# Per-slot completion semaphores for the transposed-weight ring in the cross-attention stage

A Trainium2 kernel in raw Bass, reviewed for correctness before it was run.

## The reference

~~~python
import numpy as np
import jax
import jax.numpy as jnp
def _softmax(x, axis=-1):
    return jax.nn.softmax(x, axis=axis)
def _gelu(x):
    return jax.nn.gelu(x, approximate=True)
def _silu(x):
    return jax.nn.silu(x)
def _sigmoid(x):
    return jax.nn.sigmoid(x)
def _layernorm(x, axis=-1, eps=1e-05):
    m = jnp.mean(x, axis=axis, keepdims=True)
    v = jnp.var(x, axis=axis, keepdims=True)
    return (x - m) / jnp.sqrt(v + eps)
def _scatter_add(tgt, idx, src, axis=0):
    return tgt.at[idx].add(src)
def _segment_sum(src, seg, n):
    return jax.ops.segment_sum(src, seg, n)
kernel_name = 'mk_decoder_postln_d1_seqx_r8_f8f59e'
def setup_inputs(seed: int=0):
    np.random.seed(seed)
    _w = jnp.asarray
    def _rec_inputs():
        import jax
        import jax.numpy as jnp
        _rk = jax.random.key(seed)
        x = 0.0002279 + 0.9999 * jax.random.normal(jax.random.fold_in(_rk, 1), (16, 100, 128), jnp.float32)
        _lenS = 100 - jax.random.randint(jax.random.fold_in(_rk, 7), (16,), 0, max(1, 100 // 4) + 1, jnp.int32)
        _lenS2 = 1444 - jax.random.randint(jax.random.fold_in(_rk, 8), (16,), 0, max(1, 1444 // 4) + 1, jnp.int32)
        _ctx_1024P = jax.random.normal(jax.random.fold_in(_rk, 11), (16, 16, 128), jnp.float32)
        _ctx_1024c = jax.random.dirichlet(jax.random.fold_in(_rk, 511), 0.3 * jnp.ones((16,), jnp.float32), (16, 1444))
        _ctx_1024t = jnp.einsum('bsk,bkd->bsd', _ctx_1024c, _ctx_1024P)
        _ctx_1024t = _ctx_1024t * jax.lax.rsqrt(jnp.mean(jnp.square(_ctx_1024t)) + 1e-12) * 0.953939
        ctx_1024 = -0.000392918 + 0.999932 * (_ctx_1024t + 0.3 * jax.random.normal(jax.random.fold_in(_rk, 611), (16, 1444, 128), jnp.float32))
        fside_Bx16_0 = 0.119436 + 0.907674 * jax.random.normal(jax.random.fold_in(_rk, 12), (16, 16), jnp.float32)
        return (x, ctx_1024, fside_Bx16_0)
    x, ctx_1024, fside_Bx16_0 = _rec_inputs()
    def _L0_attn_setup():
        import jax, jax.numpy as jnp
        import numpy as np
        EPS = 1e-06
        LN3 = 1.0986122886681098
        ROPE_BASE = 10000.0
        def exact_rmsnorm(x, g):
            ms = jnp.mean(jnp.square(x), axis=-1, keepdims=True)
            return x * jax.lax.rsqrt(ms + EPS) * g
        def ternary_rope(t):
            S, D = (t.shape[-2], t.shape[-1])
            half = D // 2
            inv_freq = 1.0 / ROPE_BASE ** (jnp.arange(half, dtype=jnp.float32) / half)
            ang = jnp.arange(S, dtype=jnp.float32)[:, None] * inv_freq[None, :]
            cos = jnp.round(jnp.cos(ang))
            sin = jnp.round(jnp.sin(ang))
            cos = jnp.concatenate([cos, cos], axis=-1)
            sin = jnp.concatenate([sin, sin], axis=-1)
            rot = jnp.concatenate([-t[..., half:], t[..., :half]], axis=-1)
            return t * cos + rot * sin
        def ternary_softmax(x, axis=-1):
            return jax.nn.softmax(x * LN3, axis=axis)
        key = jax.random.key(seed)
        ks = jax.random.split(key, 6)
        B, S, D = (4, 512, 128)
        x = jax.random.normal(ks[0], (B, S, D), dtype=jnp.float32)
        g_norm = jnp.ones((D,), dtype=jnp.float32)
        w_qkv = jax.random.normal(ks[1], (D, 3 * D), dtype=jnp.float32) * 0.02
        b_qkv = jnp.zeros((3 * D,), dtype=jnp.float32)
        w_proj = jax.random.normal(ks[2], (D, D), dtype=jnp.float32) * 0.02
        b_proj = jnp.zeros((D,), dtype=jnp.float32)
        return {'x': x, 'g_norm': g_norm, 'w_qkv': w_qkv, 'b_qkv': b_qkv, 'w_proj': w_proj, 'b_proj': b_proj}
    _L0_attn_all = _L0_attn_setup()
    _L0_attn_in = {k: v for k, v in _L0_attn_all.items() if k in ('g_norm', 'w_qkv', 'b_qkv', 'w_proj', 'b_proj')}
    del _L0_attn_all
    def _L0_xattn_setup():
        import jax, jax.numpy as jnp
        import numpy as np
        DIM = 128
        HEADS = 16
        DIM_HEAD = 64
        INNER = HEADS * DIM_HEAD
        EPS = 1e-05
        def layernorm(x, w, b):
            mu = jnp.mean(x, axis=-1, keepdims=True)
            var = jnp.mean(jnp.square(x - mu), axis=-1, keepdims=True)
            return (x - mu) * jax.lax.rsqrt(var + EPS) * w + b
        key = jax.random.key(seed)
        ks = jax.random.split(key, 9)
        b, n1, n2 = (4, 512, 32)
        x = jax.random.normal(ks[0], (b, n1, DIM), dtype=jnp.float32)
        latents = jax.random.normal(ks[1], (b, n2, DIM), dtype=jnp.float32)
        shift = jax.random.normal(ks[2], (b, HEADS), dtype=jnp.float32)
        scale = jax.random.normal(ks[3], (b, HEADS), dtype=jnp.float32)
        s = 1.0 / np.sqrt(DIM)
        Wq = jax.random.normal(ks[4], (DIM, INNER), dtype=jnp.float32) * s
        Wkv = jax.random.normal(ks[5], (DIM, 2 * INNER), dtype=jnp.float32) * s
        Wout = jax.random.normal(ks[6], (INNER, DIM), dtype=jnp.float32) * (1.0 / np.sqrt(INNER))
        ln1_w = jnp.ones((DIM,), jnp.float32)
        ln1_b = jnp.zeros((DIM,), jnp.float32)
        ln2_w = jnp.ones((DIM,), jnp.float32)
        ln2_b = jnp.zeros((DIM,), jnp.float32)
        return {'x': x, 'latents': latents, 'shift': shift, 'scale': scale, 'ln1_w': ln1_w, 'ln1_b': ln1_b, 'ln2_w': ln2_w, 'ln2_b': ln2_b, 'Wq': Wq, 'Wkv': Wkv, 'Wout': Wout}
    _L0_xattn_all = _L0_xattn_setup()
    _L0_xattn_in = {k: v for k, v in _L0_xattn_all.items() if k in ('ln1_w', 'ln1_b', 'ln2_w', 'ln2_b', 'Wq', 'Wkv', 'Wout')}
    del _L0_xattn_all
    def _L0_ffn_setup():
        import jax, jax.numpy as jnp
        import numpy as np
        H = 8
        KD = 128
        TOPK = 8
        NUM_KEYS = 32
        N_EXPERTS = NUM_KEYS * NUM_KEYS
        N_DIM = 128
        BN_EPS = 1e-05
        def gelu_new(x):
            c = jnp.sqrt(jnp.asarray(2.0 / jnp.pi, x.dtype))
            return 0.5 * x * (1.0 + jnp.tanh(c * (x + 0.044715 * x * x * x)))
        key = jax.random.key(seed)
        ks = jax.random.split(key, 5)
        b, s = (2, 128)
        x = jax.random.normal(ks[0], (b, s, N_DIM), dtype=jnp.float32)
        w_q = jax.random.normal(ks[1], (N_DIM, 2 * H * KD), dtype=jnp.float32) * 0.02
        bn_gamma = jnp.ones((2 * H * KD,), dtype=jnp.float32)
        bn_beta = jnp.zeros((2 * H * KD,), dtype=jnp.float32)
        keys = jax.random.normal(ks[2], (H, NUM_KEYS, 2, KD), dtype=jnp.float32) * 0.02
        down_embed = jax.random.normal(ks[3], (N_EXPERTS, N_DIM), dtype=jnp.float32) * 0.02
        up_embed = jax.random.normal(ks[4], (N_EXPERTS, N_DIM), dtype=jnp.float32) * 0.02
        return {'x': x, 'w_q': w_q, 'bn_gamma': bn_gamma, 'bn_beta': bn_beta, 'keys': keys, 'down_embed': down_embed, 'up_embed': up_embed}
    _L0_ffn_all = _L0_ffn_setup()
    _L0_ffn_in = {k: v for k, v in _L0_ffn_all.items() if k in ('w_q', 'bn_gamma', 'bn_beta', 'keys', 'down_embed', 'up_embed')}
    del _L0_ffn_all
    return {'x': x, 'ctx_1024': ctx_1024, 'fside_Bx16_0': fside_Bx16_0, 'L0_attn_g_norm': _L0_attn_in['g_norm'], 'L0_attn_w_qkv': _L0_attn_in['w_qkv'], 'L0_attn_b_qkv': _L0_attn_in['b_qkv'], 'L0_attn_w_proj': _L0_attn_in['w_proj'], 'L0_attn_b_proj': _L0_attn_in['b_proj'], 'L0_xattn_ln1_w': _L0_xattn_in['ln1_w'], 'L0_xattn_ln1_b': _L0_xattn_in['ln1_b'], 'L0_xattn_ln2_w': _L0_xattn_in['ln2_w'], 'L0_xattn_ln2_b': _L0_xattn_in['ln2_b'], 'L0_xattn_Wq': _L0_xattn_in['Wq'], 'L0_xattn_Wkv': _L0_xattn_in['Wkv'], 'L0_xattn_Wout': _L0_xattn_in['Wout'], 'L0_ffn_w_q': _L0_ffn_in['w_q'], 'L0_ffn_bn_gamma': _L0_ffn_in['bn_gamma'], 'L0_ffn_bn_beta': _L0_ffn_in['bn_beta'], 'L0_ffn_keys': _L0_ffn_in['keys'], 'L0_ffn_down_embed': _L0_ffn_in['down_embed'], 'L0_ffn_up_embed': _L0_ffn_in['up_embed']}
def reference(x, ctx_1024, fside_Bx16_0, L0_attn_g_norm, L0_attn_w_qkv, L0_attn_b_qkv, L0_attn_w_proj, L0_attn_b_proj, L0_xattn_ln1_w, L0_xattn_ln1_b, L0_xattn_ln2_w, L0_xattn_ln2_b, L0_xattn_Wq, L0_xattn_Wkv, L0_xattn_Wout, L0_ffn_w_q, L0_ffn_bn_gamma, L0_ffn_bn_beta, L0_ffn_keys, L0_ffn_down_embed, L0_ffn_up_embed):
    import jax
    import jax.numpy as jnp
    def _L0_attn_ref(x, g_norm, w_qkv, b_qkv, w_proj, b_proj):
        import jax, jax.numpy as jnp
        import numpy as np
        EPS = 1e-06
        LN3 = 1.0986122886681098
        ROPE_BASE = 10000.0
        def exact_rmsnorm(x, g):
            ms = jnp.mean(jnp.square(x), axis=-1, keepdims=True)
            return x * jax.lax.rsqrt(ms + EPS) * g
        def ternary_rope(t):
            S, D = (t.shape[-2], t.shape[-1])
            half = D // 2
            inv_freq = 1.0 / ROPE_BASE ** (jnp.arange(half, dtype=jnp.float32) / half)
            ang = jnp.arange(S, dtype=jnp.float32)[:, None] * inv_freq[None, :]
            cos = jnp.round(jnp.cos(ang))
            sin = jnp.round(jnp.sin(ang))
            cos = jnp.concatenate([cos, cos], axis=-1)
            sin = jnp.concatenate([sin, sin], axis=-1)
            rot = jnp.concatenate([-t[..., half:], t[..., :half]], axis=-1)
            return t * cos + rot * sin
        def ternary_softmax(x, axis=-1):
            return jax.nn.softmax(x * LN3, axis=axis)
        D = x.shape[-1]
        scale = 1.0 / jnp.sqrt(jnp.float32(D))
        residual = x
        h = exact_rmsnorm(x, g_norm)
        qkv = h @ w_qkv + b_qkv
        q, k, v = jnp.split(qkv, 3, axis=-1)
        q = ternary_rope(q)
        k = ternary_rope(k)
        scores = jnp.einsum('bsd,btd->bst', q, k) * scale
        attn = ternary_softmax(scores, axis=-1)
        o = jnp.einsum('bst,btd->bsd', attn, v)
        return o @ w_proj + b_proj + residual
    def _L0_xattn_ref(x, latents, shift, scale, ln1_w, ln1_b, ln2_w, ln2_b, Wq, Wkv, Wout):
        import jax, jax.numpy as jnp
        import numpy as np
        DIM = 128
        HEADS = 16
        DIM_HEAD = 64
        INNER = HEADS * DIM_HEAD
        EPS = 1e-05
        def layernorm(x, w, b):
            mu = jnp.mean(x, axis=-1, keepdims=True)
            var = jnp.mean(jnp.square(x - mu), axis=-1, keepdims=True)
            return (x - mu) * jax.lax.rsqrt(var + EPS) * w + b
        b = x.shape[0]
        xn = layernorm(x, ln1_w, ln1_b)
        ln = layernorm(latents, ln2_w, ln2_b)
        q = ln @ Wq
        kv = xn @ Wkv
        k, v = jnp.split(kv, 2, axis=-1)
        q = q.reshape(b, -1, HEADS, DIM_HEAD)
        k = k.reshape(b, -1, HEADS, DIM_HEAD)
        v = v.reshape(b, -1, HEADS, DIM_HEAD)
        q = q * (1.0 + scale[:, None, :, None]) + shift[:, None, :, None]
        attn_scale = DIM_HEAD ** (-0.5)
        qk = jnp.einsum('bihd,bjhd->bhij', q.astype(jnp.float32), k.astype(jnp.float32)) * attn_scale
        attn = jax.nn.softmax(qk, axis=-1).astype(v.dtype)
        out = jnp.einsum('bhij,bjhd->bihd', attn, v)
        out = out.reshape(b, -1, INNER)
        return out @ Wout
    def _L0_ffn_ref(x, w_q, bn_gamma, bn_beta, keys, down_embed, up_embed):
        import jax, jax.numpy as jnp
        import numpy as np
        H = 8
        KD = 128
        TOPK = 8
        NUM_KEYS = 32
        N_EXPERTS = NUM_KEYS * NUM_KEYS
        N_DIM = 128
        BN_EPS = 1e-05
        def gelu_new(x):
            c = jnp.sqrt(jnp.asarray(2.0 / jnp.pi, x.dtype))
            return 0.5 * x * (1.0 + jnp.tanh(c * (x + 0.044715 * x * x * x)))
        b, n, d = x.shape
        q = jnp.einsum('bnd,de->bne', x, w_q)
        mean = jnp.mean(q, axis=(0, 1))
        var = jnp.var(q, axis=(0, 1))
        q = (q - mean) * jax.lax.rsqrt(var + BN_EPS) * bn_gamma + bn_beta
        q = q.reshape(b, n, 2, H, KD).transpose(2, 0, 1, 3, 4)
        sim = jnp.einsum('pbnhd,hkpd->pbnhk', q, keys)
        sx, ix = jax.lax.top_k(sim[0], TOPK)
        sy, iy = jax.lax.top_k(sim[1], TOPK)
        all_scores = (sx[..., :, None] + sy[..., None, :]).reshape(b, n, H, TOPK * TOPK)
        all_indices = (ix[..., :, None] * NUM_KEYS + iy[..., None, :]).reshape(b, n, H, TOPK * TOPK)
        scores, pk = jax.lax.top_k(all_scores, TOPK)
        indices = jnp.take_along_axis(all_indices, pk, axis=-1)
        wd = down_embed[indices]
        wu = up_embed[indices]
        h = jnp.einsum('bnd,bnhkd->bnhk', x, wd)
        h = gelu_new(h)
        h = jax.nn.softmax(scores, axis=-1) * h
        out = jnp.einsum('bnhk,bnhkd->bnd', h, wu)
        return out
    x = _layernorm(x + _L0_attn_ref(x, L0_attn_g_norm, L0_attn_w_qkv, L0_attn_b_qkv, L0_attn_w_proj, L0_attn_b_proj), axis=-1)
    x = _layernorm(x + _L0_xattn_ref(ctx_1024, x, fside_Bx16_0, fside_Bx16_0, L0_xattn_ln1_w, L0_xattn_ln1_b, L0_xattn_ln2_w, L0_xattn_ln2_b, L0_xattn_Wq, L0_xattn_Wkv, L0_xattn_Wout), axis=-1)
    x = _layernorm(x + _L0_ffn_ref(x, L0_ffn_w_q, L0_ffn_bn_gamma, L0_ffn_bn_beta, L0_ffn_keys, L0_ffn_down_embed, L0_ffn_up_embed), axis=-1)
    return x
_drawn_inputs = setup_inputs
def setup_inputs(seed=0):
    import zlib
    import numpy as np
    out = dict(_drawn_inputs(seed))
    spreads = {'L0_attn_g_norm': (1.0, 0.6),
     'L0_attn_b_qkv': (0.0, 0.767),
     'L0_attn_b_proj': (0.0, 0.1),
     'L0_xattn_ln1_w': (1.0, 0.2),
     'L0_xattn_ln1_b': (0.0, 0.1),
     'L0_xattn_ln2_w': (1.0, 0.2),
     'L0_xattn_ln2_b': (0.0, 0.314),
     'L0_ffn_bn_gamma': (1.0, 0.6),
     'L0_ffn_bn_beta': (0.0, 0.8)}
    factors = {'L0_attn_w_qkv': 8.0,
     'L0_attn_w_proj': 4.821,
     'L0_ffn_w_q': 8.0,
     'L0_ffn_keys': 8.0,
     'L0_ffn_down_embed': 8.0,
     'L0_ffn_up_embed': 8.0}
    for name, (base, spread) in spreads.items():
        noise = np.random.default_rng([zlib.crc32(name.encode()), seed]).standard_normal(out[name].shape)
        drawn = base * np.exp(spread * noise) if base else spread * noise
        out[name] = jnp.asarray(drawn.astype(out[name].dtype))
    for name, factor in factors.items():
        out[name] = (out[name] * factor).astype(out[name].dtype)
    return out
~~~

## The kernel before

This version failed with a semaphore race:

~~~text
SemaphoreRace: Activation (I-2050) waits for semaphore $178 pT_ld >= 16, which can be met by SP (I-755) (incremented it to 16) and also by SP (I-757) (incremented it to 32): on hardware the wait may pass after either.
~~~

Parts that the change does not touch are left out, as marked.

~~~python
from contextlib import ExitStack
import concourse.bass as bass
from concourse import mybir
F32 = mybir.dt.float32
F16 = mybir.dt.float16
BF16 = mybir.dt.bfloat16
U32 = mybir.dt.uint32
ALU = mybir.AluOpType
ACT = mybir.ActivationFunctionType
AX_X = mybir.AxisListType.X
P = 128
B, S, D = 16, 100, 128
NT = B * S
G = 4
NG = B // G
T = 1444
TF = T // P
TR = T - TF * P
NTILE = TF + 1
H, DH = 16, 64
HQ = H * S
PW = NTILE * P
NM = (HQ + P - 1) // P
LN3 = 1.0986122886681098
ATT_SCALE = LN3 / float(D) ** 0.5
EPS_RMS, EPS = 1e-6, 1e-5
QA_SCALE = 64.0
HEADROOM = 6.0
FH, KEYS, KD, NE = 8, 32, 128, 1024
NB = 2 * FH
def front(nc, a, m, ps):
    with ExitStack() as ctx:
        def sb(name, shape, dt=F32):
            return ctx.enter_context(nc.sbuf_tensor(name, shape, dt))
        def sem(name):
            return ctx.enter_context(nc.semaphore(name))
# ... lines 37 to 155 left out
        LD_ATT, LD_FOLD = 16 * 19, 16 * 6
# ... lines 157 to 444 left out
        self.xa_lo = [sb(f"xa_lo{i}", [P, NTILE, D], F16) for i in range(2)]
        self.ctx_ld = [sem(f"ctx_ld{i}") for i in range(2)]
        self.init_done, self.ctx_stat, self.ctx_rstd, self.xh_done = (sem(n) for n in ("init_done", "ctx_stat", "ctx_rstd", "xh_done"))
        self.xa_hi_done, self.xa_lo_done = sem("xa_hi_done"), sem("xa_lo_done")
        self.pv_done = sem("pv_done")
        self.dve_waited = sem("dve_waited")
def context_init(pool, c):
    pool.memset(c.xh[:, :, :], 1.0).then_inc(c.init_done, 1)
    for i in range(2):
        pool.memset(c.cmv[i][:, :, :], 1.0).then_inc(c.init_done, 1)
def context_load(sp, c, a, bt):
    src = a["ctx_1024"][bass.ds(bt.index(), 1), :, :].rearrange("a t d -> (a t) d")
    sp.dma_start(c.raw[bt.par][:, 0:TF, :],
                 src[0:TF * P, :].rearrange("(p j) d -> p j d", j=TF)).then_inc(c.ctx_ld[bt.par], 16)
    sp.dma_start(c.raw[bt.par][0:TR, TF, :], src[TF * P:T, :]).then_inc(c.ctx_ld[bt.par], 16)
def context_stats(dve, c, bt, part):
    if part == 0:
        dve.wait_ge(c.ctx_ld[bt.par], bt.val(16, 32 - 16 * bt.par))
        if bt.off >= 2:
            dve.wait_ge(c.xh_done, bt.val(1, -1))
            dve.wait_ge(c.ctx_rstd, bt.val(1, 0))
    if part < 3:
        for n in range(4 * part, 4 * part + 4):
            r = rows_of(n)
            ins = dve.bn_stats(c.cst[0:r, n, :], c.raw[bt.par][0:r, n, :])
        if part == 2:
            ins.then_inc(c.ctx_stat, 1)
    else:
        dve.wait_ge(c.ctx_stat, bt.val(3, 1))
        dve.sem_inc(c.dve_waited, 1)
        for n in range(NTILE):
            r = rows_of(n)
            ins = dve.bn_aggr(c.cmv[bt.par][0:r, n, :], c.cst[0:r, n, :])
        ins.then_inc(c.ctx_stat, 1)
        dve.wait_ge(c.ctx_stat, bt.val(3, 2))
        if bt.off >= 1:
            dve.wait_ge(c.ctx_rstd, bt.val(1, 0))
        dve.tensor_scalar(c.cve[:, :], c.cmv[bt.par][:, :, 1], EPS, None, ALU.add).then_inc(c.ctx_stat, 1)
def context_rstd(pool, c, nhalf, bt):
    pool.wait_ge(c.ctx_stat, bt.val(3, 3))
    if bt.off >= 2:
        pool.wait_ge(c.xh_done, bt.val(1, -1))
    pool.tensor_tensor(out=c.crs[bt.par][:, :], in0=c.cve[:, :], in1=nhalf[:, 0:NTILE], op=ALU.pow).then_inc(c.ctx_rstd, 1)
def context_norm(dve, c, bt, part):
    if part == 0:
        dve.wait_ge(c.ctx_rstd, bt.val(1, 1))
        if bt.off >= 1:
            dve.wait_ge(c.xa_lo_done, bt.val(1, 0))
    for n in range(4 * part, 4 * part + 4):
        r = rows_of(n)
        ins = dve.tensor_scalar(c.xh[0:r, n, 1:D], c.raw[bt.par][0:r, n, 1:D], c.cmv[bt.par][0:r, n, 0:1],
                                c.crs[bt.par][0:r, n:n + 1], ALU.subtract, ALU.mult)
    if part == 2:
        ins.then_inc(c.xh_done, 1)
def context_hi(act, c, bt):
    act.wait_ge(c.xh_done, bt.val(1, 1))
    if bt.off >= 2:
        act.wait_ge(c.pv_done, NM * (bt.off - 1))
    act.activation(c.xa_hi[bt.par][:, :, :], c.xh[:, :, :], ACT.Copy).then_inc(c.xa_hi_done, 1)
def context_lo(pool, c, bt):
    pool.wait_ge(c.xa_hi_done, bt.val(1, 1))
    if bt.off >= 2:
        pool.wait_ge(c.pv_done, NM * (bt.off - 1))
    pool.tensor_tensor(out=c.xa_lo[bt.par][:, :, :], in0=c.xh[:, :, :], in1=c.xa_hi[bt.par][:, :, :],
                       op=ALU.subtract).then_inc(c.xa_lo_done, 1)
def rows_of(n):
    return P if n < TF else TR
LAG = 5
RING = 6
E_BUF, P_BUF, N_BUF = 2, 3, 4
LAST = HQ - (NM - 1) * P
GROUPS = (NM + 1) // 2
ALL_TILES = B * NM
POOL_LO = (1, 4, 7, 10)
Q_SLOTS = (0, 2, 4, 7)
Y_SLOTS = (10, 12, NM + 1, NM + 3, NM + 5, NM + 6)
Y_HEADS = tuple(tuple(range(h, min(h + 3, H))) for h in range(0, H, 3))
DRAIN = LAG + 3
def tile_cols(i):
    return slice(i * P, min((i + 1) * P, HQ))
def tile_rows(i):
    return slice(0, P) if i < NM - 1 else slice(P - LAST, P)
def tile_first_query(i):
    return min(i * P, HQ - P)
def lo_of(t):
    b, i = divmod(t, NM)
    pool = b * len(POOL_LO) + sum(k <= i for k in POOL_LO)
    return pool if i in POOL_LO else t + 1 - pool
def jobs_of(t):
    if t < 0:
        return [("q", 0, g) for g in range(4)] if t == -1 else []
    b, i = divmod(t, NM)
    out = []
    for g, s in enumerate(Y_SLOTS):
        if i == s % NM and 0 <= b - s // NM < B:
            out.append(("Y", b - s // NM, g))
    for g, s in enumerate(Q_SLOTS):
        if i == s and b + 1 < B:
            out.append(("q", b + 1, g))
    return out
JOBS = [j for t in range(-1, ALL_TILES + DRAIN) for j in jobs_of(t)]
def job_number(job):
    return JOBS.index(job)
def taken_of(k):
    return sum(j[0] == JOBS[k][0] for j in JOBS[:k + 1])
def group_end(t):
    return t % NM % 2 == 1 or t % NM == NM - 1
def group_number(t):
    return t // NM * GROUPS + t % NM // 2
def cross(nc, a, m, ps):
    with ExitStack() as ctx:
        def sb(name, shape, dt=F32):
            return ctx.enter_context(nc.sbuf_tensor(name, shape, dt))
        def sem(name):
            return ctx.enter_context(nc.semaphore(name))
        nhalf = m["nhalf"]
        w2h, sc1, kb, x1, x2 = m["w2h"], m["sc1"], m["kb"], m["x1"], m["x2"]
        qa_hi, qa_lo, ln_hi, ln_lo = m["qa_hi"], m["qa_lo"], m["ln_hi"], m["ln_lo"]
        xT_hi = [sb(f"xT_hi{i}", [D, PW], F16) for i in range(2)]
        xT_lo = [sb(f"xT_lo{i}", [D, PW], F16) for i in range(2)]
        sc_cur, kb_cur = sb("sc_cur", [D, H]), sb("kb_cur", [D, H])
        q32 = sb("q32", [D, HQ])
        q_hi = [sb(f"q_hi{i}", [D, HQ], F16) for i in range(2)]
        q_lo = [sb(f"q_lo{i}", [D, HQ], F16) for i in range(2)]
        nmax, bias = sb("nmax", [P, N_BUF]), sb("bias", [P, N_BUF])
        e32 = [sb(f"e32_{i}", [P, T]) for i in range(E_BUF)]
        p = [sb(f"p{i}", [P, 2, PW], F16) for i in range(P_BUF)]
        pT = sb("pT", [P, RING, 2 * NTILE, P], F16)
        uT = sb("uT", [D, HQ])
        ry = sb("ry", [S, H])
        acc = sb("acc", [S, D])
        yst, ymv, yve, yrs = sb("yst", [S, 6]), sb("ymv", [S, 2]), sb("yve", [S, 1]), sb("yrs", [S, 1])
        cx = m["context"]
        xa_hi, xa_lo, xh_done, xa_hi_done, xa_lo_done, pv_done, dve_waited = (
            cx.xa_hi, cx.xa_lo, cx.xh_done, cx.xa_hi_done, cx.xa_lo_done, cx.pv_done, cx.dve_waited)
        pad_done, cur_done = sem("pad_done"), sem("cur_done")
        q_hi_done, q_lo_done = sem("q_hi_done"), sem("q_lo_done")
        job_rdy, q_taken, y_taken = sem("job_rdy"), sem("q_taken"), sem("y_taken")
        s_rdy, max_done, bias_done = sem("s_rdy"), sem("max_done"), sem("bias_done")
        e_done, hi_done, lo_dve, lo_pool = sem("e_done"), sem("hi_done"), sem("lo_dve"), sem("lo_pool")
        xT_ld, pT_ld = sem("xT_ld"), sem("pT_ld")
        u_done, y_chain, y_norm, y_rstd = (sem(n) for n in ("u_done", "y_chain", "y_norm", "y_rstd"))
        block = ctx.enter_context(nc.Block())
        def score_banks(t):
            k = 3 * (t % 2)
            return ps[:, k:k + 3, :].rearrange("p a c -> p (a c)")
        def value_bank(t):
            at = group_number(t) % 2 * 2 * P + t % NM % 2 * P
            return ps[:, 6, at:at + tile_cols(t % NM).stop - tile_cols(t % NM).start]
        job_bank = ps[:, 7, :]
        @block.sync
        def _(sp):
            def turn_context(b, half, made):
                sp.wait_ge(made, b + 1)
                if b >= 2:
                    sp.wait_ge(s_rdy, NM * (b - 1))
                dst, src = ((xT_hi, xa_hi), (xT_lo, xa_lo))[half]
                sp.dma_start_transpose(dst[b % 2][:, :].rearrange("d (n q) -> d n q", q=P),
                                       src[b % 2][:, :, :].rearrange("q n d -> q (n d)")).then_inc(xT_ld, 16)
            def turn_weights(t):
                rows = tile_rows(t % NM)
                sp.wait_ge(lo_pool if t % NM in POOL_LO else lo_dve, lo_of(t))
                if t >= RING:
                    sp.wait_ge(pv_done, t - RING + 1)
                sp.dma_start_transpose(pT[:, t % RING, :, 0:rows.stop - rows.start],
                                       p[t % P_BUF][rows, :, :].rearrange("q h k -> q (h k)")).then_inc(pT_ld, 16)
            sp.wait_ge(xh_done, 1)
            context_load(sp, cx, a, Batch(None, 2))
            turn_context(0, 0, xa_hi_done)
            turn_context(0, 1, xa_lo_done)
            sp.wait_ge(pad_done, P_BUF)
            for t in range(ALL_TILES):
                b, i = divmod(t, NM)
                turn_weights(t)
                if i == 6 and b + 3 < B:
                    sp.wait_ge(xh_done, b + 2)
                    context_load(sp, cx, a, Batch(None, b + 3))
                if i == 7 and b + 1 < B:
                    turn_context(b + 1, 0, xa_hi_done)
                if i == 8 and b + 1 < B:
                    turn_context(b + 1, 1, xa_lo_done)
        @block.gpsimd
        def _(pool):
            def current(b):
                if b:
                    pool.wait_ge(q_taken, 4 * b)
                pool.tensor_copy(sc_cur[:, :], sc1[:, b, :])
                pool.tensor_copy(kb_cur[:, :], kb[:, b, :]).then_inc(cur_done, 1)
            def queries_lo(b, g):
                cols = slice(g * 4 * S, (g + 1) * 4 * S)
                pool.wait_ge(q_hi_done, 4 * b + g + 1)
                if b >= 2:
                    pool.wait_ge(s_rdy, NM * (b - 1))
                pool.tensor_tensor(out=q_lo[b % 2][:, cols], in0=q32[:, cols], in1=q_hi[b % 2][:, cols],
                                   op=ALU.subtract).then_inc(q_lo_done, 1)
            def low_half(t):
                rows = tile_rows(t % NM)
                pool.wait_ge(hi_done, t + 1)
                pool.tensor_tensor(out=p[t % P_BUF][rows, 1, 0:T], in0=e32[t % E_BUF][rows, :], in1=p[t % P_BUF][rows, 0, 0:T],
                                   op=ALU.subtract).then_inc(lo_pool, 1)
            def y_rstd_pow(b):
                pool.wait_ge(y_norm, 4 * b + 3)
                pool.tensor_tensor(out=yrs[:, :], in0=yve[:, :], in1=nhalf[0:S, 0:1], op=ALU.pow).then_inc(y_rstd, 1)
            current(0)
            for k in range(P_BUF):
                pool.memset(p[k][:, :, T:PW], 0.0).then_inc(pad_done, 1)
            for g in range(4):
                queries_lo(0, g)
            for t in range(ALL_TILES + DRAIN):
                b, i = divmod(t, NM)
                more = b + 1 < B
                if i == 0 and more:
                    current(b + 1)
                if t < ALL_TILES and i in POOL_LO:
                    low_half(t)
                for kind, of, g in jobs_of(t - 1) if t else []:
                    if kind == "q":
                        queries_lo(of, g)
                    elif g == len(Y_SLOTS) - 1:
                        y_rstd_pow(of)
                if i == 4 and more:
                    context_rstd(pool, cx, nhalf, Batch(None, b + 1))
                if i == 8 and more:
                    context_lo(pool, cx, Batch(None, b + 1))
        @block.scalar
        def _(act):
            def exponent(t):
                rows = tile_rows(t % NM)
                act.wait_ge(bias_done, t + 1)
                if t >= E_BUF:
                    act.wait_ge(lo_pool if (t - E_BUF) % NM in POOL_LO else lo_dve, lo_of(t - E_BUF))
                act.activation(e32[t % E_BUF][rows, :], score_banks(t)[rows, 0:T], ACT.Exp,
                               bias=bias[rows, t % N_BUF:t % N_BUF + 1]).then_inc(e_done, 1)
            def high_half(t):
                rows = tile_rows(t % NM)
                if t >= P_BUF:
                    act.wait_ge(pT_ld, 16 * (t - P_BUF + 1))
                act.wait_ge(e_done, t + 1)
                act.activation(p[t % P_BUF][rows, 0, 0:T], e32[t % E_BUF][rows, :], ACT.Copy).then_inc(hi_done, 1)
            def take_values(t):
                b, i = divmod(t, NM)
                act.wait_ge(pv_done, t + 1)
                if b and i == 1:
                    act.wait_ge(job_rdy, job_number(("Y", b - 1, len(Y_SLOTS) - 1)) + 1)
                at = group_number(t) % 2 * 2 * P
                cols = slice(i // 2 * 2 * P, tile_cols(i).stop)
                act.activation(uT[:, cols], ps[:, 6, at:at + cols.stop - cols.start], ACT.Copy).then_inc(u_done, 1)
            def take_queries(b, g):
                act.wait_ge(cur_done, b + 1)
                if b:
                    act.wait_ge(q_lo_done, 4 * (b - 1) + g + 1)
                act.wait_ge(job_rdy, job_number(("q", b, g)) + 1)
                for j in range(4):
                    h = 4 * g + j
                    ins = act.activation(q32[:, h * S:(h + 1) * S], job_bank[:, j * S:(j + 1) * S], ACT.Identity,
                                         bias=kb_cur[:, h:h + 1], scale=sc_cur[:, h:h + 1])
                ins.then_inc(q_taken, 1)
            def queries_hi(b, g):
                cols = slice(g * 4 * S, (g + 1) * 4 * S)
                if b >= 2:
                    act.wait_ge(s_rdy, NM * (b - 1))
                act.wait_ge(q_taken, 4 * b + g + 1)
                act.activation(q_hi[b % 2][:, cols], q32[:, cols], ACT.Copy).then_inc(q_hi_done, 1)
            for g in range(4):
                take_queries(0, g)
                queries_hi(0, g)
            for t in range(ALL_TILES + DRAIN):
                b, i = divmod(t, NM)
                if t < ALL_TILES:
                    exponent(t)
                v = t - 1 - LAG
                if 0 <= v < ALL_TILES and group_end(v):
                    take_values(v)
                asked = [j for j in jobs_of(t - 1) if j[0] == "q"] if t else []
                for _, of, g in asked:
                    take_queries(of, g)
                if t < ALL_TILES:
                    high_half(t)
                for _, of, g in asked:
                    queries_hi(of, g)
                if i == 7 and b + 1 < B:
                    context_hi(act, cx, Batch(None, b + 1))
        @block.vector
        def _(dve):
            def maximum(t):
                rows, k = tile_rows(t % NM), t % N_BUF
                dve.wait_ge(s_rdy, t + 1)
                if t >= N_BUF:
                    dve.wait_ge(e_done, t - N_BUF + 1)
                dve.tensor_reduce(nmax[rows, k:k + 1], score_banks(t)[rows, 0:T], AX_X, ALU.max, negate=True).then_inc(max_done, 1)
                dve.wait_ge(max_done, t + 1)
                dve.tensor_scalar(bias[rows, k:k + 1], nmax[rows, k:k + 1], HEADROOM, None, ALU.add).then_inc(bias_done, 1)
            def low_half(t):
                rows = tile_rows(t % NM)
                dve.wait_ge(hi_done, t + 1)
                dve.tensor_tensor(out=p[t % P_BUF][rows, 1, 0:T], in0=e32[t % E_BUF][rows, :], in1=p[t % P_BUF][rows, 0, 0:T],
                                  op=ALU.subtract).then_inc(lo_dve, 1)
            def take_heads(b, g):
                hs = Y_HEADS[g]
                yv = job_bank[0:S, 0:len(hs) * (D + 1)].rearrange("s (h n) -> s h n", n=D + 1)
                dve.wait_ge(job_rdy, job_number(("Y", b, g)) + 1)
                if g == 0 and b:
                    dve.wait_ge(y_norm, 4 * b)
                dve.reciprocal(ry[:, hs[0]:hs[-1] + 1], yv[:, :, D]).then_inc(y_chain, 1)
                for j, h in enumerate(hs):
                    dve.wait_ge(y_chain, H * b + h + 1)
                    add = x1[:, b, :] if h == 0 else acc[:, :]
                    ins = dve.scalar_tensor_tensor(out=acc[:, :], in0=yv[:, j, 0:D], scalar=ry[:, h:h + 1], in1=add,
                                                   op0=ALU.mult, op1=ALU.add)
                    if j < len(hs) - 1:
                        ins.then_inc(y_chain, 1)
                    else:
                        ins.then_inc(y_taken, 1)
                if g == len(Y_SLOTS) - 1:
                    dve.wait_ge(y_taken, len(Y_SLOTS) * (b + 1))
                    dve.bn_stats(yst[:, :], acc[:, :]).then_inc(y_norm, 1)
                    dve.wait_ge(y_norm, 4 * b + 1)
                    dve.sem_inc(dve_waited, 1)
                    dve.bn_aggr(ymv[:, :], yst[:, :]).then_inc(y_norm, 1)
                    dve.wait_ge(y_norm, 4 * b + 2)
                    dve.tensor_scalar(yve[:, :], ymv[:, 1:2], EPS, None, ALU.add).then_inc(y_norm, 1)
            def layer_norm(b):
                dve.wait_ge(y_rstd, b + 1)
                dve.tensor_scalar(x2[:, b, :], acc[:, :], ymv[:, 0:1], yrs[:, 0:1], ALU.subtract, ALU.mult).then_inc(y_norm, 1)
            for t in range(ALL_TILES + DRAIN):
                b, i = divmod(t, NM)
                if t < ALL_TILES:
                    maximum(t)
                if 0 < t <= ALL_TILES and (t - 1) % NM not in POOL_LO:
                    low_half(t - 1)
                for kind, of, g in jobs_of(t - 1) if t else []:
                    if kind == "Y":
                        take_heads(of, g)
                if b + 1 < B:
                    if i < 4:
                        context_stats(dve, cx, Batch(None, b + 1), i)
                    if i in (5, 6, 7):
                        context_norm(dve, cx, Batch(None, b + 1), i - 5)
                if i == 8 and b or t == ALL_TILES + DRAIN - 1:
                    layer_norm(b - 1)
        @block.tensor
        def _(pe):
            def job(kind, b, g):
                k = job_number((kind, b, g))
                if k:
                    pe.wait_ge(q_taken if JOBS[k - 1][0] == "q" else y_taken, taken_of(k - 1))
                if kind == "q":
                    tokens = slice(b * S, (b + 1) * S)
                    for j in range(4):
                        out, h = job_bank[:, j * S:(j + 1) * S], 4 * g + j
                        pe.matmul(out, qa_hi[:, h, :], ln_hi[:, tokens], start=True, stop=False)
                        pe.matmul(out, qa_hi[:, h, :], ln_lo[:, tokens], start=False, stop=False)
                        last = pe.matmul(out, qa_lo[:, h, :], ln_hi[:, tokens], start=False, stop=True)
                else:
                    need = NM * b + min(-(-(Y_HEADS[g][-1] + 1) * S // P), NM) - 1
                    pe.wait_ge(u_done, group_number(need) + 1)
                    for j, h in enumerate(Y_HEADS[g]):
                        last = pe.matmul(job_bank[0:S, j * (D + 1):(j + 1) * (D + 1)], uT[:, h * S:(h + 1) * S], w2h[:, h, :],
                                         start=True, stop=True)
                last.then_inc(job_rdy, 1)
            def scores(t):
                b, i = divmod(t, NM)
                if i == 0:
                    pe.wait_ge(q_lo_done, 4 * (b + 1))
                    pe.wait_ge(xT_ld, 32 * (b + 1))
                if t >= 2:
                    pe.wait_ge(e_done, t - 1)
                q0 = tile_first_query(i)
                hi, lo = q_hi[b % 2][:, q0:q0 + P], q_lo[b % 2][:, q0:q0 + P]
                for c in range(0, T, 512):
                    keys = slice(c, min(c + 512, T))
                    out = score_banks(t)[:, keys]
                    pe.matmul(out, hi, xT_hi[b % 2][:, keys], start=True, stop=False)
                    pe.matmul(out, lo, xT_hi[b % 2][:, keys], start=False, stop=False)
                    last = pe.matmul(out, hi, xT_lo[b % 2][:, keys], start=False, stop=True)
                last.then_inc(s_rdy, 1)
            def values(t):
                b, i = divmod(t, NM)
                pe.wait_ge(pT_ld, 16 * (t + 1))
                if i % 2 == 0 and group_number(t) >= 2:
                    pe.wait_ge(u_done, group_number(t) - 1)
                out = value_bank(t)
                w = tile_cols(i).stop - tile_cols(i).start
                for n in range(NTILE):
                    hi, lo = xa_hi[b % 2][:, n, :], xa_lo[b % 2][:, n, :]
                    ph, pl = pT[:, t % RING, n, 0:w], pT[:, t % RING, NTILE + n, 0:w]
                    pe.matmul(out, hi, ph, start=n == 0, stop=False)
                    pe.matmul(out, lo, ph, start=False, stop=False)
                    last = pe.matmul(out, hi, pl, start=False, stop=n == NTILE - 1)
                last.then_inc(pv_done, 1)
            for g in range(4):
                job("q", 0, g)
            for t in range(ALL_TILES + DRAIN):
                if t < ALL_TILES:
                    scores(t)
                if 0 <= t - LAG < ALL_TILES:
                    values(t - LAG)
                for j in jobs_of(t):
                    job(*j)
STEP_TOK = 2 * P
NSTEP = -(-NT // STEP_TOK)
PAD = P + 4
def step_shape(i):
    left = NT - i * STEP_TOK
    return (2, P) if left >= STEP_TOK else (-(-left // P), min(left, P))
def ffn(nc, a, m, ps, out):
    with ExitStack() as ctx, ExitStack() as early:
        def sb(name, shape, dt=F32, until=ctx):
            return until.enter_context(nc.sbuf_tensor(name, shape, dt))
        def sem(name):
            return ctx.enter_context(nc.semaphore(name))
        ident, nhalf, x2 = m["ident"], m["nhalf"], m["x2"]
        NC = NE // P
        K8 = 8
        HK = FH * K8
        QP = 32
        f_down, f_up = sb("f_down", [D, NE]), sb("f_up", [P, NC, D])
        x2T, xcT = sb("x2T", [D, NT]), sb("xcT", [D, NT])
        sim_w, sim_c = sb("sim_w", [D, NB * KEYS]), sb("sim_c", [P, NB * KEYS], BF16)
        ones_b = sb("ones_b", [P, P], BF16)
        off8 = sb("off8", [P, 1])
        iota_w = sb("iota_w", [P, P, P], F16)
        iota_c, iota_j = sb("iota_c", [P, 2 * NC, P], F16), sb("iota_j", [P, K8, K8], F16)
        simb = sb("simb", [P, 2, NB, KEYS])
        top, idx, idxf = sb("top", [P, 2, NB, K8]), sb("idx", [P, 2, NB, K8], U32), sb("idxf", [P, 2, NB, K8], F16)
        comb = sb("comb", [P, 2, FH, K8, K8])
        sc, pk = sb("sc", [P, 2, FH, K8]), sb("pk", [P, 2, FH, K8], U32)
        pij, pijf = sb("pij", [P, 2, 2, HK], U32), sb("pijf", [P, 2, 2, HK], F16)
        idxw, eq = sb("idxw", [P, 2 * NB, K8, K8], F16), sb("eq", [P, 2 * NB, K8, K8], F16)
        half4, half2 = sb("half4", [P, 2 * NB, 4, K8], F16), sb("half2", [P, 2 * NB, 2, K8], F16)
        ij = sb("ij", [P, 2, NB, K8], F16)
        eu, erc = sb("eu", [P, 2, HK], U32), sb("erc", [P, 2, 2, HK], U32)
        sel = sb("sel", [P, 3, 2, HK])
        dsc, esc = sb("dsc", [P, 2, FH, K8]), sb("esc", [P, 2, FH, K8])
        ssum, srec = sb("ssum", [P, 2, FH]), sb("srec", [P, 2, FH])
        rT, cT, w_hi, w_lo = sb("rT", [P, P], F16), sb("cT", [P, P], F16), sb("w_hi", [P, P], F16), sb("w_lo", [P, P], F16)
        eqc = sb("eqc", [P, 2 * NC, P], F16)
        mv_hi, mv_lo = sb("mv_hi", [P, 2 * NC, PAD], F16), sb("mv_lo", [P, 2 * NC, PAD], F16)
        gel = [sb(f"gel{i}", [P, NC, 2 * P]) for i in range(2)]
        wgt = sb("wgt", [P, NC, 2 * P])
        ost = sb("ost", [P, 2, D])
        fst, fmv, fve, frs, fnm = sb("fst", [P, 2, 6]), sb("fmv", [P, 2, 2]), sb("fve", [P, 2]), sb("frs", [P, 2]), sb("fnm", [P, 2])
        f_wq, f_wqt = sb("f_wq", [D, NB * KD], until=early), sb("f_wqt", [KD, NB, D], until=early)
        f_keys = sb("f_keys", [KD, NB, KEYS], until=early)
        f_gam, f_bet = sb("f_gam", [KD, NB], until=early), sb("f_bet", [KD, NB], until=early)
        xct = sb("xct", [S, B, D], until=early)
        msum, mean = sb("msum", [D, NG], until=early), sb("mean", [D, 1], until=early)
        cov, cw = sb("cov", [D, D], until=early), sb("cw", [KD, NB, D], until=early)
        var, vrs, gain = (sb(n, [KD, NB], until=early) for n in ("var", "vrs", "gain"))
        kscaled = sb("kscaled", [KD, NB, KEYS], until=early)
        c_rest, c_part = sb("c_rest", [1, 2, NB * KEYS], until=early), sb("c_part", [1, 2, NB * KEYS], BF16, until=early)
        iota_i, iota_f = sb("iota_i", [P, P], mybir.dt.int32, until=early), sb("iota_f", [P, P], until=early)
        early.close()
        oneh = sb("oneh", [P, P, PAD], F16)
        f_ld, f_waited = sem("f_ld"), sem("f_waited")
        fc_done, x2T_ps, x2T_done, mean_done, xcT_done = (sem(n) for n in ("fc_done", "x2T_ps", "x2T_done", "mean_done", "xcT_done"))
        xct_ps, xct_done, cov_ps, cov_done = (sem(n) for n in ("xct_ps", "xct_done", "cov_ps", "cov_done"))
        cw_ps, cw_done, var_done, vrs_done, gain_done = (sem(n) for n in ("cw_ps", "cw_done", "var_done", "vrs_done", "gain_done"))
        simc_ps, simc_hi, simc_rest, simc_done = (sem(n) for n in ("simc_ps", "simc_hi", "simc_rest", "simc_done"))
        simw_ps, simw_done, wide_done = sem("simw_ps"), sem("simw_done"), sem("wide_done")
        sim_ps, sim_done, top_done, comb_done, best_done = (sem(n) for n in ("sim_ps", "sim_done", "top_done", "comb_done", "best_done"))
        dsc_done, esc_done, pick, sel_done, selT_ps, selT_done = (sem(n) for n in ("dsc_done", "esc_done", "pick", "sel_done", "selT_ps", "selT_done"))
        wlo_done, oneh_done, g_ps, g_done, y_ps, z_done, z_rstd, fnm_done, o_done, out_done = (
            sem("f" + n) for n in ("wlo_done", "oneh_done", "g_ps", "g_done", "y_ps", "z_done", "z_rstd", "nm_done", "o_done", "out_done"))
        h_ps, gel_done = sem("h_ps"), sem("gel_done")
        wide_idx, soft_done = sem("wide_idx"), sem("soft_done")
        block = ctx.enter_context(nc.Block())
        def cols(i):
            nh, w = step_shape(i)
            return slice(i * STEP_TOK, i * STEP_TOK + nh * w)
        def groups(i):
            return step_shape(i)[1] // QP
        def group_number(i, n):
            return 4 * i + n
        def spread(v, nh):
            return v.rearrange("p (a s) -> p a s", a=nh)
        @block.sync
        def _(sp):
            for dst, src in ((f_wq[:, :], a["L0_ffn_w_q"]),
                             (f_wqt[:, 0:FH, :], a["ffn_wq_t"][0:FH * KD, :].rearrange("(n e) d -> e n d", e=KD)),
                             (f_wqt[:, FH:NB, :], a["ffn_wq_t"][FH * KD:NB * KD, :].rearrange("(n e) d -> e n d", e=KD)),
                             (f_keys[:, :, :], a["ffn_keys_t"].rearrange("e s h k -> e (s h) k")),
                             (f_gam[:, :], a["L0_ffn_bn_gamma"]),
                             (f_bet[:, :], a["L0_ffn_bn_beta"]),
                             (f_down[:, :], a["ffn_down_t"]),
                             (f_up[:, :, :], a["L0_ffn_up_embed"].rearrange("(c e) d -> e c d", e=P))):
                sp.dma_start(dst, src).then_inc(f_ld, 16)
            flat = out.rearrange("b s d -> (b s) d")
            for i in range(NSTEP):
                nh, w = step_shape(i)
                sp.wait_ge(o_done, i + 1)
                sp.dma_start(flat[cols(i), :].rearrange("(a s) d -> s a d", a=nh), ost[0:w, 0:nh, :]).then_inc(out_done, 16)
            sp.wait_ge(out_done, 16 * NSTEP)
        @block.gpsimd
        def _(pool):
            pool.iota(iota_i[:, :], pattern=[[1, P]], base=0, channel_multiplier=0).then_inc(fc_done, 1)
            pool.memset(ones_b[:, :], 1.0).then_inc(fc_done, 1)
            pool.memset(sim_c[:, :], 0.0).then_inc(fc_done, 1)
            pool.memset(off8[:, :], 0.0).then_inc(fc_done, 1)
            pool.wait_ge(fc_done, 4)
            pool.memset(off8[HK:P, :], float(NC)).then_inc(fc_done, 1)
            pool.wait_ge(fc_done, 5)
            pool.tensor_copy(iota_f[:, :], iota_i[:, :]).then_inc(fc_done, 1)
            pool.wait_ge(var_done, 3)
            pool.tensor_tensor(out=vrs[:, :], in0=var[:, :], in1=nhalf[:, 0:NB], op=ALU.pow).then_inc(vrs_done, 1)
            def combine(i):
                nh, w = step_shape(i)
                pool.wait_ge(top_done, 2 * i + 1)
                if i:
                    pool.wait_ge(best_done, 2 * i)
                for hf in range(nh):
                    ins = pool.tensor_tensor(out=comb[0:w, hf, :, :, :],
                                             in0=top[0:w, hf, 0:FH, :].rearrange("s h (i a) -> s h i a", a=1).to_broadcast([w, FH, K8, K8]),
                                             in1=top[0:w, hf, FH:NB, :].rearrange("s h (a j) -> s h a j", a=1).to_broadcast([w, FH, K8, K8]),
                                             op=ALU.add)
                ins.then_inc(comb_done, 1)
            def norm_rstd(i):
                nh, w = step_shape(i)
                pool.wait_ge(z_done, 3 * i + 3)
# ... lines 964 to 1335 left out
def decoder(nc, a, out):
    with ExitStack() as whole, ExitStack() as part:
        def sb(name, shape, dt=F32, until=whole):
            return until.enter_context(nc.sbuf_tensor(name, shape, dt))
        ps = whole.enter_context(nc.psum_tensor("ps", [P, 8, 512], F32))
# ... lines 1341 to 1351 left out
        m["context"] = Context(lambda name, shape, dt=F32: sb(name, shape, dt, part), lambda name: whole.enter_context(nc.semaphore(name)))
# ... lines 1353 to 1356 left out
def kernel(**inputs):
# ... lines 1358 to 1379 left out
    for n, v in arrays.items():
        v = np.ascontiguousarray(v)
        feed[f"in_{n}"] = v
        aps[n] = nc.dram_tensor(f"in_{n}", v.shape, mybir.dt.from_np(v.dtype), kind="ExternalInput").ap()
    out = nc.dram_tensor("out_x", (B, S, D), F32, kind="ExternalOutput").ap()
# ... lines 1385 to 1388 left out
~~~

## The change

The cross-attention stage turns each tile of softmax weights with a DMA transpose into a six-slot ring, `pT`, and all those transfers used to signal one semaphore. The change gives each ring slot its own semaphore. A wait for tile t then names the slot `t % RING` and the trip `t // RING + 1`, so a later tile's transfer cannot satisfy it. The three users, the issuing queue, the engine that refills `p` and the matmuls that consume `pT`, are moved to the new indexing.

~~~diff
--- before.py
+++ after.py
@@ -581,9 +581,9 @@
         q_hi_done, q_lo_done = sem("q_hi_done"), sem("q_lo_done")
         job_rdy, q_taken, y_taken = sem("job_rdy"), sem("q_taken"), sem("y_taken")
         s_rdy, max_done, bias_done = sem("s_rdy"), sem("max_done"), sem("bias_done")
         e_done, hi_done, lo_dve, lo_pool = sem("e_done"), sem("hi_done"), sem("lo_dve"), sem("lo_pool")
-        xT_ld, pT_ld = sem("xT_ld"), sem("pT_ld")
+        xT_ld, pT_ld = sem("xT_ld"), [sem(f"pT_ld{i}") for i in range(RING)]
         u_done, y_chain, y_norm, y_rstd = (sem(n) for n in ("u_done", "y_chain", "y_norm", "y_rstd"))
         block = ctx.enter_context(nc.Block())
         def score_banks(t):
             k = 3 * (t % 2)
@@ -606,9 +606,9 @@
                 sp.wait_ge(lo_pool if t % NM in POOL_LO else lo_dve, lo_of(t))
                 if t >= RING:
                     sp.wait_ge(pv_done, t - RING + 1)
                 sp.dma_start_transpose(pT[:, t % RING, :, 0:rows.stop - rows.start],
-                                       p[t % P_BUF][rows, :, :].rearrange("q h k -> q (h k)")).then_inc(pT_ld, 16)
+                                       p[t % P_BUF][rows, :, :].rearrange("q h k -> q (h k)")).then_inc(pT_ld[t % RING], 16)
             sp.wait_ge(xh_done, 1)
             context_load(sp, cx, a, Batch(None, 2))
             turn_context(0, 0, xa_hi_done)
             turn_context(0, 1, xa_lo_done)
@@ -677,9 +677,9 @@
                                bias=bias[rows, t % N_BUF:t % N_BUF + 1]).then_inc(e_done, 1)
             def high_half(t):
                 rows = tile_rows(t % NM)
                 if t >= P_BUF:
-                    act.wait_ge(pT_ld, 16 * (t - P_BUF + 1))
+                    act.wait_ge(pT_ld[(t - P_BUF) % RING], 16 * ((t - P_BUF) // RING + 1))
                 act.wait_ge(e_done, t + 1)
                 act.activation(p[t % P_BUF][rows, 0, 0:T], e32[t % E_BUF][rows, :], ACT.Copy).then_inc(hi_done, 1)
             def take_values(t):
                 b, i = divmod(t, NM)
@@ -819,9 +819,9 @@
                     last = pe.matmul(out, hi, xT_lo[b % 2][:, keys], start=False, stop=True)
                 last.then_inc(s_rdy, 1)
             def values(t):
                 b, i = divmod(t, NM)
-                pe.wait_ge(pT_ld, 16 * (t + 1))
+                pe.wait_ge(pT_ld[t % RING], 16 * (t // RING + 1))
                 if i % 2 == 0 and group_number(t) >= 2:
                     pe.wait_ge(u_done, group_number(t) - 1)
                 out = value_bank(t)
                 w = tile_cols(i).stop - tile_cols(i).start
~~~

## The check

The check is the build for the chip, then a run in the instruction-level simulator with its race detector on. The run must end, and the outputs must be finite and agree with the reference within bounds. The ways it can end:

A. it passes
B. a data race: two accesses to the same memory (SBUF, PSUM or DRAM) that nothing orders, a PSUM bank conflict among them
C. a semaphore race: a wait that different increments can meet, or an increment or clear that is not ordered with a wait and can change what the wait sees
D. deadlock or hang: instructions wait on each other for ever, whether the build finds the cycle, the simulator stops, or the run times out
E. NaN or inf turns up in an output or on the way
F. wrong values: finite, but they differ from the reference by more than the check allows
G. a read of memory that was never written or still holds another tile's data, or an access out of bounds
H. the build refuses the kernel: no space, an operand or instruction that the hardware rules do not allow, or a check of the builder such as low-precision accumulation
I. the chip stops the program with an error

## The review, before the run

**Changed semaphores.** Tile t adds 16 to `pT_ld[t % RING]`, so after tile t the slot holds 16·(t // 6 + 1). PE waits for exactly that in `values(t)`. ScalarE in `high_half(t)` waits for tile t−3 as `16 * ((t - P_BUF) // RING + 1)`. At t=3 this is slot 0 ≥ 16, and at t=9 it is slot 0 ≥ 32. With 208 tiles, the last wait on every slot matches its last increment.

**Can tile t+6 meet a wait meant for tile t?**
- PE: `turn_weights(t+6)` first does `sp.wait_ge(pv_done, t - RING + 1)`, which is pv_done ≥ t+1 there. PE raises that only after its own wait for tile t.
- ScalarE: its wait for tile t sits in `high_half(t+3)`. SP's transfer for t+6 waits for the low half of t+6, which waits for `hi_done` ≥ t+7, later in ScalarE's program order.
- Only one transfer per slot is therefore outstanding at any wait, so the reported race is closed.

**Other DMA semaphores.**
- `xT_ld`: two transfers per batch, wait 32·(b+1). Both are needed. Batch b+1's pair is issued after `turn_weights(13b+7)`, which depends on batch b's first scores.
- `ctx_ld`: one per parity, two transfers and a wait for both. A reload waits for `xh_done` of the batch that last used `raw`.

**Buffers.**
- `p` (3 slots): refilled after its own transpose lands. The low half follows through `hi_done`.
- `pT` (6 slots): `pv_done` guards reuse.
- `e32` (2 slots): `exponent(t)` waits for the low half of t−2.
- `nmax`/`bias` (4 slots): `e_done` ≥ t−3 frees the slot.
- `xT`, `q_hi`, `q_lo`: `s_rdy` ≥ 13·(b−1) covers batch b−2.
- `uT`: the first group of a batch waits for the last Y job of the previous batch.
- `acc`: the job chain orders groups, and `y_norm` ≥ 4b orders batches.

**Progress.** SP pauses at i=6 for `xh_done` b+2, which VectorE produces at i=7. That path needs transposes only up to tile 13b+3, already issued. The pauses at i=7 and i=8 resolve the same way. Y jobs ask for groups ScalarE took one iteration earlier: group 0 needs tile 2, taken at act iteration 9, and PE asks at 10. The last Y job is at t=214, taken at 215 within `ALL_TILES + DRAIN` = 216.

**Shapes and reads.** The last tile uses rows 64:128, w=64. Padding columns 1444:1536 are zeroed and `pad_done` is awaited. Rows 36:128 of the partial context tile hold 1.0 and meet zero weights.

**Resources.** Five more semaphores are added. The old one was number 178, and the core has 256, of which some are reserved. No SBUF changes.

**PSUM.** Score banks 0–5 and job bank 7 are handed over completely between engines. Bank 6 is not. `value_bank` keeps two groups of 256 columns in one bank. `values` waits only for `u_done` ≥ group−1, so PE may write group g+1 while `take_values` reads group g. The columns are disjoint, but the Trainium skill's page "PSUM — Partial Sum Buffer" says a TensorE write and a ScalarE read in one bank and quadrant collide even then. First possible pair: `values(2)` against `take_values(1)`, both around iteration 7. A check at bank granularity would object; a check on bytes would not. After `s_rdy(t)`, PE runs `values(t-5)` at once, while ScalarE reads the older group only after the maximum and the exponent. That tends to separate the two in time but does not order them.

**Numerics.** Splitting weights, queries and context into fp16 halves leaves errors near 2^-22. The exponent is capped near e^6, well inside fp16.

**Least trust:** the double buffering inside bank 6. After that come the FFN waits on `f_ld`, which are not visible here.

Chances: A 46%, B 29%, C 9%, D 4%, E 1%, F 7%, G 2%, H 1%, I 1%.
Forecast: A.

## The result

The version failed with a data race.

~~~text
PsumBankConflict: PSUM bank conflict (core 0): Activation READ(ps) and the earlier PE WRITE(ps) both use PSUM bank 6, partitions 0-31, and nothing orders them: the earlier instruction is PE instruction #497 and engine Activation is only synchronized with PE instructions through #404. Two engines may not access one 2048-byte PSUM bank within the same 32-partition quadrant at the same time, reads included and whether or not their bytes overlap (here partitions 0-127 on PE and 0-127 on Activation): the bank is one single-ported RAM per partition and the hardware does not arbitrate. On trn2 the NEFF runs to completion and NRT reports TRAINIUM_NC_ERROR_TYPE_PSUM_COLLISION (NRT_EXEC_COMPLETED_WITH_ERR, code 1004), a colliding read can return corrupted data and a colliding Activation or DVE write is mostly dropped; measured for every pairing of a PE write, an Activation read or write and a DVE read or write in one block, clean across quadrants and across banks. Order the two with a semaphore wait, or put them on different banks. (neuron-cc's scheduler fences such pairs, in a pass concourse does not run; Tile serializes the accesses to each PSUM bank.)
Prior Instruction I-7358 :  PE Matmult out=[dt.float32@ps_set+3456:[[4096, 128], [1, 128]]] in=[dt.float16@pT_set+12160:[[18432, 128], [1, 128]], dt.float16@xa_hi0_set+1408:[[1536, 128], [1, 128]]] start_tensor_calc=False stop_tensor_calc=True tile_size=(128, 128) tile_position=(0, 0)  update:S[pv_done]++1
Current Instruction I-2085 : ACT Activation wait:S[pv_done]>=2 out=[dt.float32@uT_set:[[1600, 128], [1, 256]]] in=[dt.float32@ps_set+3072:[[4096, 128], [1, 256]], 0, 1, 0] func=ActivationFunctionType.Copy  update:S[u_done]++1
~~~

## The repair

A later version passed the same check. Against the failing version:

~~~diff
--- before.py
+++ after.py
@@ -507,23 +507,24 @@
         pool.wait_ge(c.pv_done, NM * (bt.off - 1))
     pool.tensor_tensor(out=c.xa_lo[bt.par][:, :, :], in0=c.xh[:, :, :], in1=c.xa_hi[bt.par][:, :, :],
                        op=ALU.subtract).then_inc(c.xa_lo_done, 1)
 def rows_of(n):
     return P if n < TF else TR
 LAG = 5
 RING = 6
 E_BUF, P_BUF, N_BUF = 2, 3, 4
 LAST = HQ - (NM - 1) * P
-GROUPS = (NM + 1) // 2
+GT = 4
+GROUPS = -(-NM // GT)
 ALL_TILES = B * NM
 POOL_LO = (1, 4, 7, 10)
-Q_SLOTS = (0, 2, 4, 7)
-Y_SLOTS = (10, 12, NM + 1, NM + 3, NM + 5, NM + 6)
+Q_SLOTS = (2, 3, 7, 8)
+Y_SLOTS = (9, NM, NM + 1, NM + 4, NM + 5, NM + 6)
 Y_HEADS = tuple(tuple(range(h, min(h + 3, H))) for h in range(0, H, 3))
 DRAIN = LAG + 3
 def tile_cols(i):
     return slice(i * P, min((i + 1) * P, HQ))
 def tile_rows(i):
     return slice(0, P) if i < NM - 1 else slice(P - LAST, P)
 def tile_first_query(i):
     return min(i * P, HQ - P)
 def lo_of(t):
@@ -542,21 +543,21 @@
         if i == s and b + 1 < B:
             out.append(("q", b + 1, g))
     return out
 JOBS = [j for t in range(-1, ALL_TILES + DRAIN) for j in jobs_of(t)]
 def job_number(job):
     return JOBS.index(job)
 def taken_of(k):
     return sum(j[0] == JOBS[k][0] for j in JOBS[:k + 1])
 def group_end(t):
-    return t % NM % 2 == 1 or t % NM == NM - 1
+    return t % NM % GT == GT - 1 or t % NM == NM - 1
 def group_number(t):
-    return t // NM * GROUPS + t % NM // 2
+    return t // NM * GROUPS + t % NM // GT
 def cross(nc, a, m, ps):
     with ExitStack() as ctx:
         def sb(name, shape, dt=F32):
             return ctx.enter_context(nc.sbuf_tensor(name, shape, dt))
         def sem(name):
             return ctx.enter_context(nc.semaphore(name))
         nhalf = m["nhalf"]
         w2h, sc1, kb, x1, x2 = m["w2h"], m["sc1"], m["kb"], m["x1"], m["x2"]
         qa_hi, qa_lo, ln_hi, ln_lo = m["qa_hi"], m["qa_lo"], m["ln_hi"], m["ln_lo"]
@@ -583,20 +584,20 @@
         s_rdy, max_done, bias_done = sem("s_rdy"), sem("max_done"), sem("bias_done")
         e_done, hi_done, lo_dve, lo_pool = sem("e_done"), sem("hi_done"), sem("lo_dve"), sem("lo_pool")
         xT_ld, pT_ld = sem("xT_ld"), [sem(f"pT_ld{i}") for i in range(RING)]
         u_done, y_chain, y_norm, y_rstd = (sem(n) for n in ("u_done", "y_chain", "y_norm", "y_rstd"))
         block = ctx.enter_context(nc.Block())
         def score_banks(t):
             k = 3 * (t % 2)
             return ps[:, k:k + 3, :].rearrange("p a c -> p (a c)")
         def value_bank(t):
-            at = group_number(t) % 2 * 2 * P + t % NM % 2 * P
-            return ps[:, 6, at:at + tile_cols(t % NM).stop - tile_cols(t % NM).start]
+            cols, at = tile_cols(t % NM), t % NM % GT * P
+            return ps[:, 6, at:at + cols.stop - cols.start]
         job_bank = ps[:, 7, :]
         @block.sync
         def _(sp):
             def turn_context(b, half, made):
                 sp.wait_ge(made, b + 1)
                 if b >= 2:
                     sp.wait_ge(s_rdy, NM * (b - 1))
                 dst, src = ((xT_hi, xa_hi), (xT_lo, xa_lo))[half]
                 sp.dma_start_transpose(dst[b % 2][:, :].rearrange("d (n q) -> d n q", q=P),
@@ -678,23 +679,22 @@
             def high_half(t):
                 rows = tile_rows(t % NM)
                 if t >= P_BUF:
                     act.wait_ge(pT_ld[(t - P_BUF) % RING], 16 * ((t - P_BUF) // RING + 1))
                 act.wait_ge(e_done, t + 1)
                 act.activation(p[t % P_BUF][rows, 0, 0:T], e32[t % E_BUF][rows, :], ACT.Copy).then_inc(hi_done, 1)
             def take_values(t):
                 b, i = divmod(t, NM)
                 act.wait_ge(pv_done, t + 1)
-                if b and i == 1:
+                if b and i < GT:
                     act.wait_ge(job_rdy, job_number(("Y", b - 1, len(Y_SLOTS) - 1)) + 1)
-                at = group_number(t) % 2 * 2 * P
-                cols = slice(i // 2 * 2 * P, tile_cols(i).stop)
-                act.activation(uT[:, cols], ps[:, 6, at:at + cols.stop - cols.start], ACT.Copy).then_inc(u_done, 1)
+                cols = slice(i // GT * GT * P, tile_cols(i).stop)
+                act.activation(uT[:, cols], ps[:, 6, 0:cols.stop - cols.start], ACT.Copy).then_inc(u_done, 1)
             def take_queries(b, g):
                 act.wait_ge(cur_done, b + 1)
                 if b:
                     act.wait_ge(q_lo_done, 4 * (b - 1) + g + 1)
                 act.wait_ge(job_rdy, job_number(("q", b, g)) + 1)
                 for j in range(4):
                     h = 4 * g + j
                     ins = act.activation(q32[:, h * S:(h + 1) * S], job_bank[:, j * S:(j + 1) * S], ACT.Identity,
                                          bias=kb_cur[:, h:h + 1], scale=sc_cur[:, h:h + 1])
@@ -706,19 +706,19 @@
                 act.wait_ge(q_taken, 4 * b + g + 1)
                 act.activation(q_hi[b % 2][:, cols], q32[:, cols], ACT.Copy).then_inc(q_hi_done, 1)
             for g in range(4):
                 take_queries(0, g)
                 queries_hi(0, g)
             for t in range(ALL_TILES + DRAIN):
                 b, i = divmod(t, NM)
                 if t < ALL_TILES:
                     exponent(t)
-                v = t - 1 - LAG
+                v = t - LAG
                 if 0 <= v < ALL_TILES and group_end(v):
                     take_values(v)
                 asked = [j for j in jobs_of(t - 1) if j[0] == "q"] if t else []
                 for _, of, g in asked:
                     take_queries(of, g)
                 if t < ALL_TILES:
                     high_half(t)
                 for _, of, g in asked:
                     queries_hi(of, g)
@@ -815,20 +815,20 @@
                     keys = slice(c, min(c + 512, T))
                     out = score_banks(t)[:, keys]
                     pe.matmul(out, hi, xT_hi[b % 2][:, keys], start=True, stop=False)
                     pe.matmul(out, lo, xT_hi[b % 2][:, keys], start=False, stop=False)
                     last = pe.matmul(out, hi, xT_lo[b % 2][:, keys], start=False, stop=True)
                 last.then_inc(s_rdy, 1)
             def values(t):
                 b, i = divmod(t, NM)
                 pe.wait_ge(pT_ld[t % RING], 16 * (t // RING + 1))
-                if i % 2 == 0 and group_number(t) >= 2:
-                    pe.wait_ge(u_done, group_number(t) - 1)
+                if i % GT == 0 and t:
+                    pe.wait_ge(u_done, group_number(t))
                 out = value_bank(t)
                 w = tile_cols(i).stop - tile_cols(i).start
                 for n in range(NTILE):
                     hi, lo = xa_hi[b % 2][:, n, :], xa_lo[b % 2][:, n, :]
                     ph, pl = pT[:, t % RING, n, 0:w], pT[:, t % RING, NTILE + n, 0:w]
                     pe.matmul(out, hi, ph, start=n == 0, stop=False)
                     pe.matmul(out, lo, ph, start=False, stop=False)
                     last = pe.matmul(out, hi, pl, start=False, stop=n == NTILE - 1)
                 last.then_inc(pv_done, 1)
~~~

## Which parts matter

Each of these was run through the same check:

- the repair without its part at lines 715 to 715 (from `v = t - 1 - LAG`) of the failing version: passed the check
- the repair without its part at lines 592 to 593 (from `at = group_number(t) % 2 * 2 * P + t % NM % 2 * P`) of the failing version: gave wrong values ("output 0 (16, 100, 128): relative error 5.480e-01 (under 2e-2 is asked for); farthest at (0, 94, 1): 1.4758269786834717 for -3.865861177444458")
- the repair without its part at lines 687 to 691 (from `if b and i == 1:`) of the failing version: read memory that it had not written, or went out of bounds ("RuntimeError: Attempt to read data for sbuf tensor uT (id: 98) accessed memory that's potentially conflicting with /   - wv_t (line 34, ")
- only the part of the repair at lines 516 to 520 (from `GROUPS = (NM + 1) // 2`) of the failing version: failed with a data race, as before
- only the part of the repair at lines 715 to 715 (from `v = t - 1 - LAG`) of the failing version: failed with a data race, as before
- the repair without its part at lines 551 to 553 (from `return t % NM % 2 == 1 or t % NM == NM - 1`) of the failing version: failed with a data race, as before

## Why

**The fault.** Two engines share PSUM bank 6, and nothing orders PE's write of one group with ScalarE's read of the group before. `value_bank` places two groups of 256 columns in that bank: `at = group_number(t) % 2 * 2 * P + t % NM % 2 * P`. In `values`, PE waits for the reader only with `if i % 2 == 0 and group_number(t) >= 2:` and `pe.wait_ge(u_done, group_number(t) - 1)`. That protects the columns of group g−2. It lets PE write group g while ScalarE reads group g−1 from the other half of the same bank.

**Decoding the message.**
- The ScalarE read starts at ps+3072 = 6·512, is 256 wide and waits `pv_done` >= 2. It is `take_values(1)`, the copy of group 0.
- The PE write starts at ps+3456 = 3072+384, the second tile of an odd group. Its weights are at pT+12160 = 3·3072 + 23·128, so ring slot 3, last low-half block. It is the last matmul of `values(3)`, in group 1.

**Order of events.** With `v = t - 1 - LAG`, ScalarE takes tile 1 in its iteration 7, after `exponent(7)`. That waits for `bias_done`, hence for the maximum and for `scores(7)`. This is its latest link to PE.

PE goes on with `values(2)` (36 matmuls), the query job of slot 7 (12), `scores(8)` (9) and `values(3)` (36). That is 93 matmuls, exactly 497 − 404. None of these waits for `take_values(1)`. `scores(8)` asks for `e_done` >= 7, which is `exponent(6)`. `values(2)` is in group 1, so its condition is false, and `values(3)` is odd. The first PE wait on `u_done` for values is at `values(4)`. So `values(2)` and `values(3)` are both unordered with the read.

The diff under test touches none of these lines. The semaphore race on `pT_ld` is not what this run reports, and the later version that passed keeps the six semaphores. The bank lines are identical in the version before, whose run stopped on the semaphore race.

**What the repair does.** It gives the whole bank to one group of four tiles (`GT = 4`). `value_bank` uses offset `t % NM % GT * P`, and `group_end` and `group_number` follow. PE starts a group with `if i % GT == 0 and t:` and `pe.wait_ge(u_done, group_number(t))`, so every earlier group has been read. ScalarE reads only after the group's last `pv_done`. The bank passes whole from one engine to the other, so this is a cure and not a silencing.

**What the runs decide.**
- Without the `group_end`/`group_number` part the race returns. Groups still end every two tiles, while PE waits only every four.
- Without the `value_bank` part, values are wrong. Tiles 0 and 2 of a group land on the same columns, and the reader copies columns that do not hold its group.
- Without the `take_values` part, `uT` is read where it was not written. Ending at i = 3, the old slice fills only columns 256:512.
- `v = t - LAG` is not needed: the repair passes without it, and alone it leaves the race. It only takes a group one iteration earlier.
- The constants and slots alone leave the race.

**Not settled.** No run removes the new PE wait by itself. By reading, the old condition would let tile 8 start while group 1 is still being read. Whether `Q_SLOTS` and `Y_SLOTS` had to move was not run apart from the constants they came with. Keeping pairs of tiles and waiting for `u_done >= group_number(t)` at each tile with even `i` after the first would also order the bank, not run.

## On a chip

Yes, if the two accesses coincide: the Trainium skill's page "PSUM — Partial Sum Buffer" reports that a TensorE write and a ScalarE read in one bank and quadrant, disjoint columns included, raise `PSUM_COLLISION` (status 1004) and can return wrong data in the read. Whether this kernel's timing would make them overlap on a chip is not shown.

## The review in hindsight

The review found the cause and then forecast A. It named bank 6, quoted the `u_done` ≥ group−1 rule, paired `take_values(1)` with group 1 and gave B 29%.

The step that went wrong is to stop at "A check at bank granularity would object; a check on bytes would not." It left open whether disjoint columns count. The page it had just cited answers that on the chip they do, and outcome B in the list of the check names a PSUM bank conflict.

The next sentences lean on timing: the maximum and the exponent tend to "separate the two in time but does not order them". A missing order is what a race detector reports, so that sentence already held the verdict.

Listing PE's waits after `scores(7)` would have closed it. The condition `group_number(t) >= 2` is false for `values(2)`, `values(3)` is odd, `scores(8)` waits only for `exponent(6)`, and the query job's `q_taken` >= 7 is met by `take_queries(1, 2)` in ScalarE's iteration 5. The `pT_ld` waits are for tiles 2 and 3, whose transposes do not depend on the reader. The 93 matmuls from `values(2)` through `values(3)` are therefore free of any wait for the reader. The tool reported `values(3)`, the end of that same window, where the review named `values(2)`.

## What to carry to other kernels

When a PSUM buffer is doubled, check that the halves lie in different banks or different quadrants. Disjoint columns of one bank do not separate two engines, and within one bank a wait that protects only the columns about to be overwritten is too weak. List every wait the writer meets between the reader's last link to it and the write: if none depends on the reader, directly or through another engine, the two are unordered whatever the likely timing. When a change cures the first error a tool reported, review the untouched lines after it too, because the earlier run may have stopped before reaching them.
